# A change to a kernel

A Trainium2 kernel in raw Bass. Each change is traced through the code before it is run; then its result is given, and at the end why.

## The inputs

The reference program's inputs, by name, type and shape:

~~~text
x: float32 [2, 1024, 256]
ctx_1024: float32 [2, 154, 256]
fside_Bx16xSxS2_0: float32 [2, 16, 1024, 154]
mask_Bx16xSxS2_bk1: bool [2, 16, 1024, 154]
L0_attn_W_to: float32 [128, 256]
L0_attn_log_decay: float32 [64]
L0_attn_frequencies: float32 [64]
L0_attn_W_from: float32 [256, 128]
L0_attn_ln1_g: float32 [256]
L0_attn_ln1_b: float32 [256]
L0_attn_ln3_g: float32 [256]
L0_attn_ln3_b: float32 [256]
L0_attn_W_ffn1: float32 [1024, 256]
L0_attn_b_ffn1: float32 [1024]
L0_attn_W_ffn2: float32 [256, 1024]
L0_attn_b_ffn2: float32 [256]
L0_xattn_Wq: float32 [256, 256]
L0_xattn_bq: float32 [256]
L0_xattn_Wk: float32 [256, 256]
L0_xattn_bk: float32 [256]
L0_xattn_Wv: float32 [256, 256]
L0_xattn_bv: float32 [256]
L0_xattn_Wo: float32 [256, 256]
L0_xattn_bo: float32 [256]
L0_ffn_w1: float32 [1024, 256]
L0_ffn_conv_w: float32 [1024, 1, 3]
L0_ffn_conv_b: float32 [1024]
L0_ffn_w2: float32 [256, 1024]
L1_attn_Q: float32 [64, 256, 16]
L1_attn_K: float32 [64, 256, 16]
L1_attn_V: float32 [64, 256, 16]
L1_attn_W: float32 [256, 64, 16]
L1_xattn_q_weights: float32 [256, 16, 64]
L1_xattn_k_weights: float32 [256, 16, 64]
L1_xattn_v_weights: float32 [256, 16, 64]
L1_xattn_g_weights: float32 [256, 16, 64]
L1_xattn_g_bias: float32 [16, 64]
L1_xattn_o_weights: float32 [16, 64, 256]
L1_xattn_o_bias: float32 [256]
L1_ffn_w_gate: float32 [768, 256]
L1_ffn_w_up: float32 [768, 256]
L1_ffn_w_down: float32 [256, 768]
~~~

## The kernel

This version passes the check below. Parts that the changes do not touch are left out, as marked.

~~~python
from contextlib import ExitStack
import numpy as np
import concourse.bass as bass
from concourse import mybir
F32 = mybir.dt.float32
F32R = mybir.dt.float32r
BF16 = mybir.dt.bfloat16
U8 = mybir.dt.uint8
I16 = mybir.dt.int16
U16 = mybir.dt.uint16
ALU = mybir.AluOpType
ACT = mybir.ActivationFunctionType
AX = mybir.AxisListType
P = 128
B, S, D = 2, 1024, 256
N = B * S
NT = N // P
# ... lines 18 to 24 left out
EC = 8
# ... lines 26 to 33 left out
class Signals:
    def __init__(self, nc, ctx):
        self.nc, self.ctx, self.made = nc, ctx, {}
    def __call__(self, name):
        if name not in self.made:
            self.made[name] = self.ctx.enter_context(self.nc.semaphore(name.replace(".", "_")))
# ... lines 40 to 43 left out
    def wait_ge(self, name, value):
        if value > self.met.get(name, 0):
            self.met[name] = value
            self.eng.wait_ge(self.sem(name), value)
# ... lines 48 to 50 left out
    def add(self, *steps):
        for step in steps:
            kind = step[0]
            self.count[kind] = self.count.get(kind, 0) + 1
            self.number[step] = self.count[kind]
            self.steps.append(step)
# ... lines 57 to 155 left out
        bank, name, value = turn_room(k, L, T)
# ... lines 157 to 204 left out
        bank, half = turn_room(k, L, T)[0], net_half(L, T)
# ... lines 206 to 217 left out
def flips_tensor(e, w, k):
    sem = k.sem
    def flip(n):
        kind, srcs, dst, bank, by = k.flips[n]
# ... lines 222 to 226 left out
        if kind == "context":
            w.wait_ge("load.context", 32)
            w.wait_ge("ln.put", NT)
# ... lines 230 to 233 left out
        if kind == "w1i":
            w.wait_ge("identb", 1)
            w.wait_ge("tern.clip", 1)
            w.wait_ge("x.kept", len(k.ahead))
        if kind == "w2i":
            w.wait_ge("tern.clip", 2)
        if kind in ("qk", "v"):
            w.wait_ge("load." + kind, 32 if kind == "qk" else 16)
            w.wait_ge("t1.hb", EC * NT // 4)
            w.wait_ge("t1.tap", vector_chunk(NT // 4, 0))
            w.wait_ge("t1.xqT", NT // 2)
# ... lines 245 to 254 left out
        idn = k.identb if kind in ("w1i", "w2i") else k.ident
# ... lines 256 to 260 left out
    kind, srcs, dst, bank, by = k.flips[n]
    bank = k.room.get(("flip", n), (bank,))[0]
    return k.PS[:, bank, :] if srcs[0].dtype == F32 else k.PS[:, bank, :].bitcast(BF16), srcs[0].shape[0], srcs[0].shape[1]
def flip_source(k, n):
    kind, srcs, dst, bank, by = k.flips[n]
# ... lines 266 to 289 left out
def opening_tiles(k, sb, sc):
# ... lines 291 to 306 left out
    k.wj = sb("wj", [P, EC * D], scope=sc)
# ... lines 308 to 313 left out
    k.wr = [sb("t1", [P, EC * D], scope=sc), sb("t2", [P, DC * EC * P], scope=sc)]
    k.wi = [sb("t1i", [P, EC * D], BF16, scope=sc), sb("t2i", [P, DC * EC * P], BF16, scope=sc)]
def opening_order(k):
# ... lines 317 to 319 left out
    o.add(("open",), ("warm", 0))
    ahead, behind = [[(kind, 0, T0 + lane) for lane in range(LANES)] for T0 in (0, BT) for kind in ("stats",)]
    o.add(*ahead, *[("aggr", 0, T) for *_, T in ahead])
    for (*_, T), (*_, U) in zip(ahead, behind):
        o.add(("unit", 0, T), ("stats", 0, U), ("aggr", 0, U), ("turn", 0, T), ("warm", 1 + T), ("put", 0, T))
    for *_, U in behind:
        o.add(("unit", 0, U), ("turn", 0, U), ("warm", 1 + U), ("put", 0, U))
    o.add(("flip", 0), ("flip", 1), ("parameters",), ("coefficients",), ("spectrum", 0))
    o.meet()
def opening_sync(e, w, k):
    sem, a = k.sem, k.a
    def open_():
# ... lines 332 to 344 left out
        e.dma_start(k.wr[0][:, :].rearrange("p (c d) -> p c d", c=EC), a["L0_ffn_w1"].rearrange("(c p) d -> p c d", p=P)).then_inc(sem("load.ternary"), 16)
# ... lines 346 to 377 left out
def opening_vector(e, w, k):
    sem = k.sem
    def open_():
        w.wait_ge("zeroed", 2)
        e.tensor_copy(k.identb[:, :], k.ident[:, :]).then_inc(sem("identb"), 1)
# ... lines 383 to 441 left out
def opening_tensor(e, w, k):
    sem, at = k.sem, k.order.at
    def warm(n):
        w.wait_ge("zeroed", 2)
        w.wait_ge("blank", 1)
        blank = k.x0P["Wq"][:, 0, :]
        if n == 0:
            for _ in range(8):
                e.matmul(k.PS[:, 0, :], k.ident[:, :], blank, start=True, stop=True)
            return
        w.wait_ge("identb", 1)
        for _ in range(2):
            e.matmul(k.PS[:, 0, :], k.identb[:, :], blank.bitcast(BF16)[:, 0:512], start=True, stop=True)
# ... lines 455 to 463 left out
    return {"spectrum": spectrum, "warm": warm}
LAST = "ueueessnsunsnussnnnusuueununuennnnnssssssussusuueuuuut"
def recurrence_order(k):
# ... lines 467 to 485 left out
    k.x0flipped = sum(by == "scalar" for *_, by in k.flips)
    v = k.wi[0][:, :].rearrange("p (c d) -> p c d", c=EC)
# ... lines 488 to 491 left out
    for n, j in enumerate(range(0, EC, 2)):
        k.flip_of("w2i", [v[:, c, q * P:(q + 1) * P] for q in (j, j + 1) for c in range(DC)],
                  k.w2i[:, j:j + 2, :].rearrange("p q d -> p (q d)"), 6 + n % 2, "scalar")
    third = list(range(second[-1] + 1, len(k.flips)))
    k.flipped = sum(by == "scalar" for *_, by in k.flips)
# ... lines 497 to 542 left out
    needs["taps", 0] = [("put", 2, NT - 1)]
# ... lines 544 to 564 left out
GAPS = dict(value=26.5, piece=33.5, f0=3.5, f0l=8, sum1=14, shift1=6.5, turn1=4.5, up0=4.5, up=5.5, down0=6.5, down1=2, sum2=8.5, sum2l=17, shift2=6, turn2=16.5,
            turn2l=5, score=11, score1=2, top=18, top3=0.5, peak=7, mix=23, spread=11.5, normal=16.5, inv=0, back=0, out=3, sum3=18, shift3=33, r3=4.5)
# ... lines 567 to 585 left out
def network_chain(t):
# ... lines 587 to 591 left out
        for kind, wait in (*(beside if aside(L, t) else alone), ("put", 0)):
# ... lines 593 to 597 left out
    yield from norm(1, g["sum1"], g["shift1"], 0 if late else g["turn1"])
# ... lines 599 to 603 left out
def recurrence_vector(e, w, k):
    sem, at = k.sem, k.order.at
    def tern_scale():
        w.wait_ge("aside", 1)
        e.tensor_scalar(k.wsc[:, 2:4], k.PS[:, 0, 0:2], 1.0 / (D * EC * P), 1e-5, ALU.mult, ALU.max).then_inc(sem("tern.factor"), 1)
# ... lines 609 to 774 left out
def near_sums(T):
    g = GAPS
    yield g["mix"], ("n.mix", T)
    yield g["spread"], ("n.spread", T)
# ... lines 779 to 785 left out
        for kind, wait in (("sum", g["sum3"]), ("mean", 0), ("square", 0), ("root", 0), ("shift", g["shift3"]), ("side", 0)):
            yield wait, (kind, 3, T)
    else:
        for kind, wait in (("r", g["r3"]), ("stats", 0), ("aggr", 0), ("unit", 0)):
            yield wait, (kind, 3, T)
def near_tensor(e, w, k):
    sem, at, PS = k.sem, k.order.at, k.PS
# ... lines 793 to 805 left out
    def query(T):
# ... lines 807 to 810 left out
        for m in range(4):
            for c in range(DC):
                y = e.matmul(PS[:, 2 + n % 2, m * P:(m + 1) * P], k.x0P["Wq"][:, c, m * P:(m + 1) * P], k.XT[:, c, T * P:(T + 1) * P],
                             start=m == 0 and c == 0, stop=c == DC - 1, skip_group_check=True)
        y.then_inc(sem("n.query"), 1)
    def score(T, part):
# ... lines 817 to 823 left out
        for m in range(3) if part == 0 else (3,):
            for j in range(4):
                if part:
                    w.wait_ge("n.max", 16 * (n - 1) + 3 * (j + 1))
                y = e.matmul(PS[:, 4 + j, m % 3 * S2:(m % 3 + 1) * S2], k.nqT[32 * j:32 * j + 32, n % 2, m, :], k.nkT[32 * j:32 * j + 32, m, b, 0:S2],
                             start=True, stop=True, skip_group_check=True)
        y.then_inc(sem("n.score"), 1)
    def peak(T):
        n = at("n.query", T)
        w.wait_ge("n.max", 16 * n)
        for m in range(4):
            y = e.matmul(PS[:, 2 + n % 2, m * P:(m + 1) * P], k.nnm[:, m, :, :].rearrange("p j v -> p (j v)"), k.ident[:, :], start=False, stop=True, skip_group_check=True)
        y.then_inc(sem("n.peak"), 1)
    def turned(T):
        n, b = at("n.query", T), T // BT
        w.wait_ge("n.q", 2 * n)
        for m in range(4):
            for j in range(4):
                y = e.matmul(PS[:, 4 + j, m * P:(m + 1) * P], k.nkT[32 * j:32 * j + 32, m, b, 0:P], k.nqT[32 * j:32 * j + 32, n % 2, m, :],
                             start=True, stop=True, skip_group_check=True)
        y.then_inc(sem("n.turned"), 1)
        for m in range(4):
            for j in range(4):
                y = e.matmul(PS[32 * j:32 * j + 32, 2 + n % 2, m * P:(m + 1) * P], k.nkT[32 * j:32 * j + 32, m, b, P:P + 32], k.nqT[32 * j:32 * j + 32, n % 2, m, :],
                             start=True, stop=True, skip_group_check=True)
        y.then_inc(sem("n.turned"), 1)
    def mix(T):
# ... lines 851 to 854 left out
        for m in range(4):
            for j in range(4):
                e.matmul(PS[32 * j:32 * j + 32, 2 + n % 2, m * P:(m + 1) * P], k.nV[b][:, 4 * m + j, :], k.nPT[:, j, m * P:(m + 1) * P], start=m == 0, stop=False, skip_group_check=True)
        for m in range(4):
            y = e.matmul(PS[:, 2 + n % 2, m * P:(m + 1) * P], k.nVt[b][:, m, :, :].rearrange("p j v -> p (j v)"), k.nPt[:, m * P:(m + 1) * P],
                         start=False, stop=True, skip_group_check=True)
        y.then_inc(sem("n.mix"), 1)
    def spread(T):
# ... lines 863 to 866 left out
        y.then_inc(sem("n.spread"), 1)
# ... lines 868 to 882 left out
    return {"n.key": key, "n.value": value, "n.query": query, "n.score": score, "n.peak": peak, "n.turned": turned, "n.mix": mix, "n.spread": spread, "n.back": back, "n.out": out}
def near_scalar(e, w, k):
    sem, at, PS = k.sem, k.order.at, k.PS
# ... lines 886 to 891 left out
            y = e.activation(k.nqT[:, n % 2, m, :], PS[:, 2 + n % 2, m * P:(m + 1) * P], ACT.Identity, bias=k.x0qs[:, m:m + 1])
        y.then_inc(sem("n.q"), 1)
    def query(T):
        n = at("n.query", T)
        w.wait_ge("n.query", n)
        w.wait_ge("n.turned", 2 * (n - 2))
        queries(n)
    def peak(T):
        n = at("n.query", T)
        w.wait_ge("n.score", 2 * n)
        w.wait_ge("n.peak", n)
        queries(n)
    def turned(T):
        n = at("n.query", T)
        w.wait_ge("n.mix", n - 1)
        w.wait_ge("n.turned", 2 * n - 1)
        for j in range(4):
            e.activation(k.nPT[:, j, :], PS[:, 4 + j, :], ACT.Exp).then_inc(sem("n.exp"), 1)
        w.wait_ge("n.turned", 2 * n)
        e.activation(k.nPt[:, :], PS[:, 2 + n % 2, :], ACT.Exp).then_inc(sem("n.exp"), 1)
    def mix(T):
        n = at("n.query", T)
        w.wait_ge("n.mix", n)
        w.wait_ge("n.spread", n - 1)
        e.copy(k.nyS[:, :, :].rearrange("p m q -> p (m q)"), PS[:, 2 + n % 2, :]).then_inc(sem("n.yS"), 1)
    def back(T):
        n = at("n.query", T)
        w.wait_ge("n.back", n)
        w.wait_ge("n.out", n - 1)
        e.copy(k.nyT[:, :, :].rearrange("p c q -> p (c q)"), PS[:, 2 + n % 2, 0:D]).then_inc(sem("n.yT"), 1)
    return {"n.key": key, "n.query": query, "n.peak": peak, "n.turned": turned, "n.mix": mix, "n.back": back}
def near_vector(e, w, k):
    sem, at, PS = k.sem, k.order.at, k.PS
    def piece(b, i):
        w.wait_ge("n.value", b + 1)
        w.wait_ge("zero", 2)
        heads = lambda x: x.rearrange("p (h v) -> p h v", v=16)
        bv = heads(k.x0bv[:, :])
        if i == 0:
            e.tensor_tensor(k.nV[b][:, :, 0:16], heads(PS[:, 4 + b, 0:D]), bv, ALU.add)
            return
        j = i - 1
        y = e.tensor_tensor(k.nVt[b][32 * j:32 * j + KT, :, j, 0:16], heads(PS[0:KT, 4 + b, D:2 * D])[:, j:H:4, :], bv[0:KT, j:H:4, :], ALU.add)
        if i == 4:
            y.then_inc(sem("value.done"), 1)
    def top(T, i):
        n = at("n.query", T)
        m, j = (i % 3, i // 3) if i < 12 else (3, i - 12)
        w.wait_ge("n.peak", n - 1)
        w.wait_ge("n.score", 2 * n - (i < 12))
        e.tensor_reduce(k.nnm[:, m, j, 0:1], PS[:, 4 + j, m % 3 * S2:(m % 3 + 1) * S2], AX.X, ALU.max, negate=True).then_inc(sem("n.max"), 1)
    def inverse(T):
        n = at("n.query", T)
        w.wait_ge("n.spread", n)
        w.wait_ge("n.back", n - 1)
        e.reciprocal(k.nrl[:, :], PS[:, 2 + n % 2, :].rearrange("p (h v) -> p h v", v=32)[:, :, 16]).then_inc(sem("n.rl"), 1)
    def normal(T):
        n = at("n.query", T)
        own = PS[:, 2 + n % 2, :].rearrange("p (h v) -> p h v", v=32)
        w.wait_ge("n.rl", n)
        e.tensor_tensor(k.ny[:, :].rearrange("p (h v) -> p h v", v=16), own[:, :, 0:16], bass.AP(k.nrl, 0, [[H, P], [1, H], [0, 16]]), ALU.mult).then_inc(sem("n.y"), 1)
    def r(L, T):
        n = at("n.query", T)
        w.wait_ge("n.out", n)
        if aside(3, T - 1):
            w.wait_ge("ln.side", at("side", 3, T - 1))
        e.tensor_tensor(k.r4[:, lane_of(3, T), :], PS[:, 2 + n % 2, D:2 * D], k.xt(T), ALU.add).then_inc(sem("ln.r"), 1)
    return {"n.piece": piece, "n.top": top, "n.inverse": inverse, "n.normal": normal, "r3": r}
def ternary_tiles(k, sb, sc):
    k.hb = sb("hb", [P, B, EC, S + 2], scope=sc)
    k.cw = sb("cw", [P, EC, 4], scope=sc)
    k.s1 = sb("s1", [P, 2, 4, 4], scope=sc)
    k.s2 = sb("s2", [P, 2, 4, 4], scope=sc)
    k.tqT = sb("tqT", [P, 2, DC, 512], scope=sc)
    k.cv = sb("cv", [P, RING, 512], scope=sc)
    k.cd = sb("cd", [P, 2, 3, P], scope=sc)
    k.hs = sb("hs", [P, 2, 512, EC], scope=sc)
    k.mxt = sb("mxt", [P, 512], scope=sc)
    k.dg = sb("dg", [P, 4, P], scope=sc)
    k.rsb = sb("rsb", [P, 512], scope=sc)
# ... lines 972 to 977 stand in the diff
    return EC * 3 // 4 * u + j - j // 4
def chunk_of(n):
    u, r = divmod(n, EC * 3 // 4)
    return u, r + r // 3
def conv_slot(u, j):
    return EC * (u // 2 * 2 + 1) + j + 1 + (5 if u == 3 else u % 2 if by_tensor(j) else 0)
def ternary_begin():
    yield 0, ("taps", 0)
    yield 1, ("t1.steps", 0)
    for kind in ("t1.scale", "t1.round"):
        for T in range(4):
            yield 0 if T else 1, (kind, T)
    yield 1, ("t1.turn", 0, 0)
    yield 0, ("t1.turn", 0, 1)
def ternary_order(k):
    o = k.order
    blocks = NT // 4
    slots = {}
    def put(n, *steps):
        slots.setdefault(n, []).extend(steps)
    k.raw = [x[0:64, :] for x in (k.hb[:, 0, :, :].rearrange("p j s -> p (j s)")[:, 0:D * H], k.hb[:, 0, :, :].rearrange("p j s -> p (j s)")[:, D * H:2 * D * H],
                                  k.hb[:, 1, :, :].rearrange("p j s -> p (j s)")[:, 0:D * H])]
    n0 = len(k.flips)
    for m in range(3):
        v = k.raw[m].rearrange("q (d h) -> q h d", h=H)
        for c in range(DC):
            for hf in range(2):
                k.flip_of(("qk", "qk", "v")[m], [v[:, hf * 8 + q, c * P:(c + 1) * P] for q in range(8)], (m, c, hf), len(k.flips) % 3, "scalar")
    o.add(("taps", 1), ("t2.diagonals",))
    for u in range(blocks):
        for j in range(EC):
            put(conv_slot(u, j) + 1, ("t2.silu", u, j))
    for u in range(blocks):
        for j in range(EC):
            put(EC * u + j, ("t1.mm", u, j))
    for u in range(blocks):
        for j in range(EC):
            put(conv_slot(u, j), ("t2.conv", u, j))
    for u in range(blocks):
        n, across = ((18, 19), (19, 22), (34, 35), (39, 40))[u]
        put(n, ("t2.max", u))
        put(across, ("t2.across", u))
        put(across + 1, ("t2.steps", u), ("t2.diag", u))
        put(across + 2, ("t2.spread", u))
        for i, T in enumerate(range(4 * u, 4 * u + 4)):
            m = across + 3 + u % 2 - u // 3 + i
            put(m, ("t2.scale", T), ("t2.round", T))
            put(m + 1, ("t2.mm", T))
            put(m + 2, ("r", 4, T), ("stats", 4, T), ("aggr", 4, T))
            put(m + 3, ("unit", 4, T))
            put(m + 4, ("turn", 4, T), ("put", 4, T))
    for u in range(1, blocks):
        n = EC * (u - 1)
        put(n, ("t1.steps", u))
        for i, T in enumerate(range(4 * u, 4 * u + 4)):
            put(n + 1 + i, ("t1.scale", T))
            put(n + 2 + i, ("t1.round", T))
        put(n + 4, ("t1.turn", u, 0))
        put(n + 6, ("t1.turn", u, 1))
    n = EC * blocks + 2
    put(EC * 2 + 3, ("causal_load", 0))
    put(EC * 4 + 3, ("causal_load", 1))
    for i in range(12):
        put(n + 4 + (i // 2 if i < 8 else i // 2 + 1), ("flip", n0 + i))
    for kind, m in (("cq", 8), ("ck", 11), ("cv", 13)):
# ... lines 1043 to 1048 stand in the diff
    k.room["cv", 0, 0] = (7, "c.k", 1)
    k.first = {kind: sum(k.flips[x[1]][4] == "scalar" for x in o.steps if x[0] == "flip" and x[1] < n0 + 4 * i + 4) for i, kind in enumerate(("cq", "ck", "cv"))}
    convs = [x[1:] for x in o.steps if x[0] == "t2.conv"]
    k.conv_pe = [x for x in convs if by_tensor(x[1])]
    k.conv_dve = [x for x in convs if not by_tensor(x[1])]
    for T in range(NT):
        k.room["turn", 4, T] = (6, "ln.put", o.at("put", 4, T) - 1)
def ternary_vector(e, w, k):
    sem, at, PS = k.sem, k.order.at, k.PS
    def small(name, u, s, src, weight):
        e.tensor_reduce(s[:, 0, :], src, AX.X, ALU.max, apply_absolute_value=True).then_inc(sem(name), 1)
        w.wait_ge(name, 5 * u + 1)
        e.tensor_scalar(s[:, 0, :], s[:, 0, :], 1e-5, None, ALU.max).then_inc(sem(name), 1)
        w.wait_ge(name, 5 * u + 2)
        e.reciprocal(s[:, 1, :], s[:, 0, :]).then_inc(sem(name), 1)
        e.tensor_scalar(s[:, 3, :], s[:, 0, :], weight, 1.0 / 127.0, ALU.mult, ALU.mult).then_inc(sem(name), 1)
        w.wait_ge(name, 5 * u + 3)
        e.tensor_scalar(s[:, 2, :], s[:, 1, :], 127.0, None, ALU.mult).then_inc(sem(name), 1)
    def steps1(u):
        if u == 0:
            w.wait_ge("rec.out", BT)
        for T in range(4 * u, 4 * u + 4):
            if aside(3, T):
                w.wait_ge("ln.side", at("side", 3, T))
            else:
                w.wait_ge("ln.unit", at("unit", 3, T))
        small("t1.small", u, k.s1[:, u % 2, :, :], k.X[:, 4 * u * D:4 * (u + 1) * D].rearrange("p (t d) -> p t d", t=4), k.wsc[:, 2:3])
    def round1(T):
        w.wait_ge("t1.scale", T + 1)
        e.tensor_scalar(k.xs4[:, T % 4, :], k.xs4[:, T % 4, :], MAGIC, k.s1[:, T // 4 % 2, 3, T % 4:T % 4 + 1], ALU.subtract, ALU.mult).then_inc(sem("t1.round"), 1)
    def diagonals():
        w.wait_ge("load.ternary", 64)
        for q in range(2):
            for n in range(3):
                y = e.tensor_scalar(k.cd[:, q, n, :], k.ident[:, :], k.cw[:, 4 * q + 3, n:n + 1], None, ALU.mult)
        y.then_inc(sem("t2.diagonals"), 1)
    def conv(u, j):
        if by_tensor(j):
            return
        n = vector_chunk(u, j)
        y = k.cv[:, n % RING, :]
        w.wait_ge("zero", 3 + u // 2)
        w.wait_ge("t1.tap", n + 1)
        e.scalar_tensor_tensor(y, tap(k, u, j, 0), k.cw[:, j, 0:1], y, ALU.mult, ALU.add).then_inc(sem("t2.taps"), 1)
        w.wait_ge("t2.taps", 2 * k.conv_dve.index((u, j)) + 1)
        if u % 2 == 0:
            w.wait_ge("t1.hb", EC * (u + 1) + j + 1)
        e.scalar_tensor_tensor(y, tap(k, u, j, 2), k.cw[:, j, 2:3], y, ALU.mult, ALU.add).then_inc(sem("t2.taps"), 1)
    def most(u):
        w.wait_ge("t2.silu", at("t2.silu", u, EC - 1))
        w.wait_ge("t2.across", u)
        e.tensor_reduce(k.mxt[:, :], k.hs[:, u % 2, :, :], AX.X, ALU.max, apply_absolute_value=True).then_inc(sem("t2.max"), 1)
    def steps2(u):
        w.wait_ge("t2.across", u + 1)
        small("t2.small", u, k.s2[:, u % 2, :, :], PS[:, 3, :].rearrange("p (t q) -> p t q", t=4), k.wsc[:, 3:4])
    def diag(u):
        w.wait_ge("t2.small", 5 * (u + 1))
        w.wait_ge("t2.spread", u)
        inverse = bass.AP(k.s2, (u % 2 * 4 + 2) * 4, [[32, P], [1, 4], [0, P]])
        e.tensor_tensor(k.dg[:, :, :], bass.AP(k.ident, 0, [[P, P], [0, 4], [1, P]]), inverse, ALU.mult).then_inc(sem("t2.diag"), 1)
    def scale2(T):
        u, q = T // 4, T % 4
        w.wait_ge("t2.rsb", u + 1)
        w.wait_ge("t2.round", T - 1)
        e.tensor_tensor(k.hm_[:, T % 2, :, :], k.hs[:, u % 2, q * P:(q + 1) * P, :], bass.AP(k.rsb, q * P, [[512, P], [1, P], [0, EC]]), ALU.mult).then_inc(sem("t2.scale"), 1)
    def round2(T):
        w.wait_ge("t2.scale", T + 1)
        w.wait_ge("t2.mm", T - 1)
        e.tensor_scalar(k.hq[:, T % 2, :, :], k.hm_[:, T % 2, :, :], MAGIC, MAGIC, ALU.add, ALU.subtract).then_inc(sem("t2.round"), 1)
    def r(L, T):
        w.wait_ge("t2.mm", T + 1)
        e.scalar_tensor_tensor(k.r4[:, T % 2, :], PS[:, 4 + T % 2, 0:D], k.s2[:, T // 4 % 2, 3, T % 4:T % 4 + 1], k.xt(T), ALU.mult, ALU.add).then_inc(sem("ln.r"), 1)
    return {"t1.steps": steps1, "t1.round": round1, "t2.diagonals": diagonals, "t2.conv": conv, "t2.max": most, "t2.steps": steps2, "t2.diag": diag, "t2.scale": scale2, "t2.round": round2, "r4": r}
def tap(k, u, j, n):
    return k.hb[:, u // 2, j, u % 2 * 512 + n:u % 2 * 512 + n + 512]
def ternary_tensor(e, w, k):
    sem, at, PS = k.sem, k.order.at, k.PS
    def turn1(u, hf):
        w.wait_ge("t1.round", 4 * u + 2 * hf + 2)
        w.wait_ge("t1.xqT", at("t1.turn", u, hf) - 1)
        if u:
            w.wait_ge("ln.r", at("r", 3, NT - 1))
        for c in range(DC):
            for q in range(2):
                m = e.transpose(PS[:, 2 if u else 1, (2 * c + q) * P:(2 * c + q + 1) * P], k.xs4[:, 2 * hf + q, c * P:(c + 1) * P], k.ident[:, :])
        m.then_inc(sem("t1.turn"), 1)
    def mm1(u, j):
        n = EC * u + j + 1
        w.wait_ge("t1.xqT", 2 * u + 2)
        if n > 2:
            w.wait_ge("t1.hb", n - 2)
            before = divmod(n - 3, EC)
            if not by_tensor(before[1]):
                w.wait_ge("t1.tap", vector_chunk(*before) + 1)
        for c in range(DC):
            m = e.matmul(PS[:, n % 2, :], k.w1f[:, c, j * P:(j + 1) * P], k.tqT[:, u % 2, c, :], start=c == 0, stop=c == DC - 1)
        m.then_inc(sem("t1.mm"), 1)
    def conv(u, j):
        if not by_tensor(j):
            return
        w.wait_ge("zero", 3 + u // 2)
        w.wait_ge("t2.diagonals", 1)
        w.wait_ge("t1.hb", EC * (u + (u + 1) % 2) + j + 1)
        n = k.conv_pe.index((u, j))
        if n:
            w.wait_ge("t2.silu", at("t2.silu", *k.conv_pe[n - 1]))
        for n in range(3):
            m = e.matmul(PS[:, 7, :], k.cd[:, j // 4, n, :], tap(k, u, j, n), start=n == 0, stop=n == 2)
        m.then_inc(sem("t2.conv"), 1)
    def across(u):
        w.wait_ge("t2.max", u + 1)
        w.wait_ge("t2.rsb", u)
        for q in range(4):
            m = e.transpose(PS[:, 3, q * P:(q + 1) * P], k.mxt[:, q * P:(q + 1) * P], k.ident[:, :])
        m.then_inc(sem("t2.across"), 1)
# ... lines 1164 to 1169 stand in the diff
            w.wait_ge("ln.r", at("r", 4, T - 2))
# ... lines 1171 to 1177 stand in the diff
        if b:
            return
        w.wait_ge("net.from", 2 * BT)
        e.dma_start(k.cw[:, :, 0:3], a["L0_ffn_conv_w"].rearrange("(c p) o t -> p c (o t)", p=P)).then_inc(sem("load.ternary"), 16)
        e.dma_start(k.cw[:, :, 3], a["L0_ffn_conv_b"].rearrange("(c p) -> p c", p=P)).then_inc(sem("load.ternary"), 16)
    def scale1(T):
        u = T // 4
        w.wait_ge("t1.small", 5 * (u + 1))
        if u:
            w.wait_ge("t1.turn", at("t1.turn", u - 1, T % 4 // 2))
        e.activation(k.xs4[:, T % 4, :], k.xt(T), ACT.Identity, scale=k.s1[:, u % 2, 2, T % 4:T % 4 + 1], bias=k.magic[:, 0:1]).then_inc(sem("t1.scale"), 1)
    def turn1(u, hf):
        w.wait_ge("t1.turn", at("t1.turn", u, hf))
        if u >= 2:
            w.wait_ge("t1.mm", EC * (u - 1))
        e.copy(k.tqT[:, u % 2, :, hf * 256:(hf + 1) * 256], PS[:, 2 if u else 1, :].rearrange("p (c q) -> p c q", c=DC)).then_inc(sem("t1.xqT"), 1)
    def mm1(u, j):
        n = EC * u + j + 1
        w.wait_ge("load.ternary", 64)
        w.wait_ge("t1.mm", n)
        e.copy(tap(k, u, j, 1), PS[:, n % 2, :]).then_inc(sem("t1.hb"), 1)
        if by_tensor(j):
            return
        v = vector_chunk(u, j)
        if v >= RING:
            w.wait_ge("t2.silu", at("t2.silu", *chunk_of(v - RING)))
        e.activation(k.cv[:, v % RING, :], PS[:, n % 2, :], ACT.Identity, scale=k.cw[:, j, 1:2], bias=k.cw[:, j, 3:4]).then_inc(sem("t1.tap"), 1)
    def silu(u, j):
        dst = k.hs[:, u % 2, :, j]
        if u >= 2:
            w.wait_ge("t2.scale", 4 * (u - 1))
        if by_tensor(j):
            w.wait_ge("t2.conv", k.conv_pe.index((u, j)) + 1)
            e.activation(dst, PS[:, 7, :], ACT.Silu, bias=k.cw[:, j, 3:4]).then_inc(sem("t2.silu"), 1)
        else:
            v = vector_chunk(u, j)
            w.wait_ge("t2.taps", 2 * k.conv_dve.index((u, j)) + 2)
            e.activation(dst, k.cv[:, v % RING, :], ACT.Silu).then_inc(sem("t2.silu"), 1)
    def spread(u):
        w.wait_ge("t2.spread", u + 1)
        w.wait_ge("t2.scale", 4 * u)
        e.copy(k.rsb[:, :], PS[:, 3, :]).then_inc(sem("t2.rsb"), 1)
    return {"taps": taps, "t1.scale": scale1, "t1.turn": turn1, "t1.mm": mm1, "t2.silu": silu, "t2.spread": spread}
def ternary_pool(e, w, k):
    sem = k.sem
    def taps(b):
        w.wait_ge("net.down", 2 * BT)
        if b:
            w.wait_ge("n.mix", NT)
        e.memset(k.hb[:, b, :, 0:S + 2:S + 1], 0.0).then_inc(sem("zero"), 1)
    return {"taps": taps}
def causal_tiles(k, sb, sc, inner):
    k.YT = sb("YT", [P, HP, S], scope=sc)
    k.WzT = sb("WzT", [P, HP, D], scope=sc)
    k.fsrc = sb("fsrc", [P, 3 * IC * D], scope=sc)
    k.fraw = {n: k.fsrc[:, i * IC * D:(i + 1) * IC * D] for i, n in enumerate(("gate", "up", "down"))}
    k.cmask = sb("cmask", [P, P], scope=inner)
    k.cm0 = sb("cm0", [P, 2, 4], scope=inner)
    k.cnm = sb("cnm", [P, 2, 4], scope=inner)
    k.cl = sb("cl", [P, 2, 4], scope=inner)
    k.crl = sb("crl", [P, 2, 4], scope=inner)
    k.fam = sb("fam", [P, 16], scope=inner)
    k.fs = sb("fs", [P, 16], scope=inner)
    k.wqkv = [sb(f"w{n}T", [P, DC, H * 64], scope=inner) for n in "qkv"]
    for n, (kind, srcs, dst, bank, by) in enumerate(k.flips):
        if kind in ("qk", "v"):
            k.flips[n] = (kind, srcs, k.wqkv[dst[0]][:, dst[1], dst[2] * 512:(dst[2] + 1) * 512], bank, by)
    k.wz = k.YT[:, 6:8, :]
    k.wzp = [t[:, :, :].rearrange("p n d -> p (n d)") for t in (k.r4, k.xs4)]
    k.qT = [sb(f"qT{s}", [P, S], scope=inner) for s in range(2)]
    k.kT = [sb(f"kT{s}", [P, S], scope=inner) for s in range(2)]
    k.V = [sb(f"V{s}", [P, BT, P], scope=inner) for s in range(2)]
    k.px = [sb(f"px{s}", [P, 2, S], scope=inner) for s in range(2)]
    k.pT = [sb(f"pT{s}", [P, 2 * BT, P], scope=inner) for s in range(2)]
def causal_order(k):
    o = k.order
    n0 = len(k.flips)
    for n, p in enumerate(range(0, HP, 2)):
        k.flip_of("wz", [k.wzp[c][:, q * P:(q + 1) * P] for q in (p, p + 1) for c in range(DC)],
                  k.WzT[:, p:p + 2, :].rearrange("p q d -> p (q d)"), 4 + n % 2, ("vector", "scalar")[n % 2])
# ... lines 1258 to 1260 left out
    beside = [[] for _ in rounds]
# ... lines 1262 to 1321 left out
def tail_order(k):
# ... lines 1323 to 1338 left out
    chains = [[[("zout", T)], [("r", 5, T), ("stats", 5, T), ("aggr", 5, T)], [("unit", 5, T), ("turn", 5, T), ("put", 5, T)]] for T in range(BT, NT)]
    rounds = len(chains) + 2
    for n in range(rounds):
        o.add(*[step for i, chain in enumerate(chains) if 0 <= n - i < 3 for step in chain[n - i]])
        for _ in range(len(extra) * (n + 1) // rounds - len(extra) * n // rounds):
            o.add(*extra[_ + len(extra) * n // rounds])
    for T in range(BT, NT):
# ... lines 1346 to 1361 left out
        self.before = [sum(len(x) for x in self.tiles[:n]) for n in range(len(self.tiles) + 1)]
# ... lines 1363 to 1376 left out
def causal_groups(n):
    blocks = [(h, t, j) for h in (1, 0) for t, (_, qt) in enumerate(causal_rounds()[n]) for j in range(qt + 1)]
    return [blocks[i:i + 4] for i in range(0, len(blocks), 4)]
def causal_tensor(e, w, k):
    sem, at, PS, rounds = k.sem, k.order.at, k.PS, Rounds()
    def cq(u, blk):
        b, pair = u // HP, u % HP
        bank, name, value = k.room["cq", u, blk]
# ... lines 1385 to 1393 left out
        bank, name, value = k.room["ck", u, blk]
# ... lines 1395 to 1403 left out
        bank, name, value = k.room["cv", u, hf]
# ... lines 1405 to 1413 left out
    def cs(n):
        for t, u, qt, start in rounds.places(n):
# ... lines 1416 to 1418 left out
            for lo in [c0] + ([512] if c0 < 512 < c1 else []):
                hi = min(c1, (lo // 512 + 1) * 512)
                for h in range(2):
# ... lines 1422 to 1424 left out
                    y = e.matmul(PS[:, 2 * h + lo // 512, lo % 512:lo % 512 + hi - lo], k.qT[u % 2][rows_, qt * P:(qt + 1) * P], k.kT[u % 2][rows_, lo - c0:hi - c0],
                                 start=True, stop=True, skip_group_check=True)
                    if hi == c1:
                        y.then_inc(sem("c.score"), 1)
    def ct(n):
        starts = [start for *_, start in rounds.places(n)]
# ... lines 1431 to 1437 left out
    def cp(n):
        for i in range(len(causal_groups(n))):
            by, m, _ = k.piece["ct", n, i]
            w.wait_ge("c.pT." + by, m)
        w.wait_ge("c.y", n)
        for t, u, qt, start in rounds.places(n):
            w.wait_ge("c.v", at("cv", u, qt // 4))
            c = causal_column(n, t) * P
            for j in range(qt + 1):
                for h in range(2):
                    y = e.matmul(PS[h * 64:(h + 1) * 64, 6, c:c + P], k.V[u % 2][:, j, h * 64:(h + 1) * 64], k.pT[n % 2][:, (1 - h) * BT + start + j, :],
                                 start=j == 0, stop=j == qt, skip_group_check=True)
        y.then_inc(sem("c.pv"), 1)
    def zout(T):
        t, bank = T % BT, TAIL_BANKS[T % LANES]
# ... lines 1453 to 1464 left out
def causal_scalar(e, w, k):
    sem, at, PS, rounds = k.sem, k.order.at, k.PS, Rounds()
    def cq(u, blk):
        w.wait_ge("c.qmm", at("cq", u, blk))
        w.wait_ge("t2.conv", len(k.conv_pe))
# ... lines 1470 to 1491 left out
    def turned(n, i):
        group, (_, _, m) = causal_groups(n)[i], k.piece["ct", n, i]
# ... lines 1494 to 1508 left out
def causal_vector(e, w, k):
    sem, at, PS, rounds = k.sem, k.order.at, k.PS, Rounds()
# ... lines 1511 to 1522 left out
    earlier = {}
# ... lines 1524 to 1537 left out
    def ct(n):
        group, (_, _, m) = causal_groups(n)[2], k.piece["ct", n, 2]
# ... lines 1540 to 1572 left out
def causal_sync(e, w, k):
    sem, a = k.sem, k.a
    def load(part):
        if part < 2:
            w.wait_ge("t2.silu", k.order.at("t2.silu", *((1, EC - 1), (3, 3))[part]))
# ... lines 1578 to 1612 left out
def cross_order(k):
    o = k.order
    o.add(("x.clear",), ("x.fetch", 1), ("x.query", 0, 0), ("x.query", 0, 1))
    for g in range(NT + 1):
        new, old = g < NT, g > 0
# ... lines 1618 to 1632 left out
            o.add(("turn", 6, g - 2), ("put", 6, g - 2), ("f.tile", g - 2))
        if old:
            o.add(("x.mix", g - 1, 0), ("x.mix", g - 1, 1))
        if g + 1 < NT:
# ... lines 1637 to 1641 left out
        if g + 2 < NT:
            o.add(("x.fetch", g + 2))
    T = NT - 1
# ... lines 1645 to 1656 left out
def cross_tensor(e, w, k):
    sem, at, PS = k.sem, k.order.at, k.PS
# ... lines 1659 to 1664 left out
        bank = kept("x.key", m)
# ... lines 1666 to 1671 left out
        bank = kept("x.value", b, p0)
# ... lines 1673 to 1677 left out
        bank = kept("x.tail", p0)
# ... lines 1679 to 1693 left out
        bank, name, value = k.xroom["x.query", g, hf]
        w.wait_ge(name, value)
        project("q", g, hf, bank).then_inc(sem("x.query"), 1)
    def score(g, n):
        b = g // BT
        w.wait_ge("x.qT", at("x.query", g, 1))
        for h in range(GROUP * n, min(H, GROUP * (n + 1))):
# ... lines 1701 to 1703 left out
            y = e.matmul(PS[:, bank, c], k.xqT[r0:r0 + 64, m, :], k.xkT[r0:r0 + 64, m, b * S2:(b + 1) * S2], start=True, stop=True, skip_group_check=True)
        y.then_inc(sem("x.score"), 1)
    def turn(g, n):
        bank, name, value = k.xroom["x.turn", g, n]
# ... lines 1708 to 1714 left out
        bank, name, value = k.xroom["x.gate", g, hf]
        w.wait_ge(name, value)
        project("g", g, hf, bank).then_inc(sem("x.gate"), 1)
    def mix(g, tail):
        b = g // BT
        banks = [k.xroom["x.mix", g, n][0] for n in range(2)]
        if tail:
            for m in range(HP):
                r0 = m % 2 * 64
                y = e.matmul(PS[:, banks[m % 2], m // 2 * P:(m // 2 + 1) * P], k.xVt[b][r0:r0 + 64, m, :], k.xPT[r0:r0 + 64, 16 + m // 2, :],
                             start=False, stop=True, skip_group_check=True)
# ... lines 1726 to 1731 left out
        for m in range(HP):
            for j in range(2):
                h = m * 2 + j
                e.matmul(PS[j * 64:(j + 1) * 64, banks[m % 2], m // 2 * P:(m // 2 + 1) * P], k.xV[b][:, h * 64:(h + 1) * 64], k.xPT[:, h, :],
                         start=m < 2, stop=False, skip_group_check=True)
# ... lines 1737 to 1746 left out
    sem, at, PS = k.sem, k.order.at, k.PS
# ... lines 1748 to 1776 left out
        bank = k.xroom["x.gate", g, hf][0]
# ... lines 1778 to 1786 left out
    sem, at, PS = k.sem, k.order.at, k.PS
# ... lines 1788 to 1880 left out
def swiglu_order(k):
# ... lines 1882 to 1884 left out
    def project(s, v):
        return [*[("f.mm", s, v, m) for m in range(HALF)], ("f.max", s, v)]
# ... lines 1887 to 1912 left out
    chains = [[("f.round", T), ("f.down", T), ("r", 7, T), ("stats", 7, T), ("aggr", 7, T), ("unit", 7, T), ("store", T)] for T in range(NT)]
    late = (0, 1, 2, 2, 2, 3, 3)
    for n in range(NT + late[-1]):
        o.add(*[step for T in range(NT) for step, gap in zip(chains[T], late) if T + gap == n])
# ... lines 1917 to 1919 left out
def swiglu_sync(e, w, k):
# ... lines 1921 to 1924 left out
    def end():
        for lane in range(LANES):
            w.wait_ge(f"store{lane}", 16 * NT // LANES)
    return {"store": store, "end": end}
SCALES = (2, 4, 6, 11, 15)
def swiglu_vector(e, w, k):
    sem, at, PS = k.sem, k.order.at, k.PS
# ... lines 1932 to 1958 left out
    def acc(n):
        if n == 0:
            w.wait_ge("f.tile", NT)
# ... lines 1962 to 2021 left out
def swiglu_tensor(e, w, k):
    sem, at, PS = k.sem, k.order.at, k.PS
# ... lines 2024 to 2030 left out
    def mm(h, v, m):
        n, i, m = at("f.mm", h, v, m), v // 2, v % 2 * HALF + m
# ... lines 2033 to 2036 left out
        x.then_inc(sem("f.mm"), 1)
# ... lines 2038 to 2045 left out
    return {"f.gm": gm, "f.step": step, "f.mm": mm, "f.down": down}
def swiglu_scalar(e, w, k):
    sem, at, PS = k.sem, k.order.at, k.PS
# ... lines 2049 to 2054 left out
    def mm(h, v, m):
        n, i, m = at("f.mm", h, v, m), v // 2, v % 2 * HALF + m
        w.wait_ge("f.mm", n)
# ... lines 2058 to 2078 left out
    return {"f.in": input_, "f.mm": mm, "f.even": even, "f.up": up_, "f.second": second, "f.round": round_}
# ... lines 2080 to 2109 left out
def build(nc, a, out):
    ctx = ExitStack()
    with ctx:
# ... lines 2113 to 2118 left out
        k.PS = ctx.enter_context(nc.psum_tensor("PS", [P, 8, 512], F32))
        k.X = sb("X", [P, NT * D])
# ... lines 2121 to 2132 left out
        k.identb = sb("identb", [P, P], BF16)
# ... lines 2134 to 2140 left out
        k.w1f = sb("w1f", [P, DC, EC * P], scope=early)
        k.w2i = sb("w2i", [P, EC, D], BF16, scope=early)
# ... lines 2143 to 2156 left out
        k.xam = sb("xam", [P, NT])
# ... lines 2158 to 2218 left out
~~~

## The check

Each version is built for the chip and then run in the instruction-level simulator with its race detector on. The run must end, and the outputs must be finite and agree with the reference within bounds. A version can fail by a data race, a semaphore race, a deadlock, NaN or inf, wrong values, a read of memory that it has not written, or a refusal by the build. The simulator fills memory that was never written with NaN and refuses most reads of bytes that still belong to an earlier tile.

## Change 1, to the kernel above

~~~diff
--- before.py
+++ after.py
@@ -972,6 +972,7 @@
     k.hm_ = sb("hm_", [P, WIDE, P, EC], scope=sc)
     k.hq = sb("hq", [P, WIDE, P, EC], BF16, scope=sc)
 RING = 9
+WARM = range(33, 38)
 def by_tensor(j):
     return j % 4 == 3
 def vector_chunk(u, j):
@@ -1043,6 +1044,8 @@
         put(n + m, (kind, 0, 0))
     for n in sorted(slots):
         o.add(*slots[n])
+        if n in WARM:
+            o.add(("t.warm", n))
     o.meet()
     k.room["cq", 0, 0] = (7, "t2.silu", o.at("t2.silu", 3, EC - 1))
     k.room["ck", 0, 0] = (7, "c.q", 1)
@@ -1164,6 +1167,11 @@
     def spread(u):
         w.wait_ge("t2.diag", u + 1)
         e.matmul(PS[:, 3, :], k.ones[:, :], k.dg[:, :, :].rearrange("p t q -> p (t q)"), start=True, stop=True).then_inc(sem("t2.spread"), 1)
+    def warm(n):
+        w.wait_ge("t1.hb", EC * NT // 4 - 1)
+        w.wait_ge("t1.tap", vector_chunk(NT // 4 - 1, EC - 2) + 1)
+        for _ in range(8):
+            e.matmul(PS[:, 1, 0:D], k.identb[:, :], k.w2i[:, 0, :], start=True, stop=True, skip_group_check=True)
     def mm2(T):
         w.wait_ge("t2.round", T + 1)
         if T >= 2:
@@ -1171,7 +1179,7 @@
         for j in range(EC):
             m = e.matmul(PS[:, 4 + T % 2, 0:D], k.hq[:, T % 2, :, j], k.w2i[:, j, :], start=j == 0, stop=j == EC - 1)
         m.then_inc(sem("t2.mm"), 1)
-    return {"t1.turn": turn1, "t1.mm": mm1, "t2.conv": conv, "t2.across": across, "t2.spread": spread, "t2.mm": mm2}
+    return {"t1.turn": turn1, "t1.mm": mm1, "t2.conv": conv, "t2.across": across, "t2.spread": spread, "t2.mm": mm2, "t.warm": warm}
 def ternary_scalar(e, w, k):
     sem, at, a, PS = k.sem, k.order.at, k.a, k.PS
     def taps(b):
~~~

### Trace

1. Hunks in order.
 - `WARM = range(33, 38)`: a module constant holding slots 33 to 37.
 - `ternary_order`: after the steps of each such slot, `o.add(("t.warm", n))`.
 - `warm(n)` in `ternary_tensor`: two waits (`t1.hb`, `t1.tap`), then eight matmuls reading `k.identb` and `k.w2i[:, 0, :]` and writing `PS[:, 1, 0:D]`, which is bank 1, 256 columns. No increment.
 - The returned dict gains `"t.warm"`.

2. Do the slots exist? EC = 8 and NT = 16, so blocks = 4. `conv_slot(3, j)` = 8·3 + j + 1 + 5 = 30 to 37, and `put(conv_slot(u, j), ("t2.conv", u, j))` fills 33 to 37. Five steps are added, numbered 33 to 37, each key unique. Only the tensor dict shown names "t.warm". The order's dispatch is left out. The loop variable `n` is not read after the loop; the later lines use `n0`.

3. Wait values. `EC * NT // 4 - 1` = 31. `vector_chunk(3, 6)` = 6·3 + 6 − 1 = 23, so the tap wait is 24. ScalarE increments `t1.hb` once per chunk, 32 in total, and `t1.tap` once for each of 6·4 = 24 vector chunks. Both targets are reachable. Each has one incrementing engine, so no two different increments compete for the value.

4. Who holds bank 1 before slot 33? `mm1(u, j)` writes `PS[:, n % 2, :]` with n = 8u + j + 1. (3,6) is n = 31, bank 1; (3,7) is n = 32, bank 0. Bank 1 is read by `e.copy(tap(k, u, j, 1), PS[:, n % 2, :])`, which makes `t1.hb` 31, and by the `k.cv` activation, which makes `t1.tap` 24, since j = 6 is not `by_tensor`. Waiting for 31 alone does not cover the activation; the second wait does. Chunk 32 may still be read by ScalarE while warm runs, but that is bank 0.

5. Other readers of bank 1 nearby? `turn1` uses bank 1 only at u = 0; its copy into `tqT` precedes the `mm1` writes of that bank, since `mm1` waits for `t1.xqT`. In the printed ternary steps, across and spread use bank 3, mm2 banks 4 and 5, conv bank 7, layer-4 turns bank 6. None is bank 1.

6. After warm: could a flip's result be overwritten? The qkv flips use `len(k.flips) % 3`, so banks 0 to 2. They sit at `n + 4 + ...` with n = 34, so slot 38 first; the last warm closes slot 37. Both writers are on TensorE, and the Trainium skill's TensorE page states that matmuls start and complete in program order. A flip's reader waits for a flip that comes after every warm matmul. Eight 64-column transposes fill all 512 columns, so nothing of warm remains there. The `start=True` clearing affects only bank 1, where no accumulation group is open: n = 31 finished with `stop` before `t1.hb` reached 31.

7. Are the operands written? `identb` is bf16 [128, 128], awaited by TensorE at the opening (`w.wait_ge("identb", 1)`). `w2i` is bf16 [P, 8, 256]; its slice is 128×256. Both operands are bf16 and the fp32 output of 1 KiB fits in a bank. Does `w2i` arrive before slot 33? For u = 0, across = 19, so m = 22 and `t2.mm` 0 stands at slot 23: TensorE already reads all eight j of `w2i` there. Warm needs no readiness beyond that.

8. Does a later tile take `w2i` while warm reads it? mm2 for T = 15 comes later: across 40, m = 40 + 3 + 1 − 1 + 3 = 46, mm at 47. Its `t2.mm` increment follows all warm reads in order, so a reuse that honours mm2 honours warm too.

9. Can warm(33) wait for ever? ScalarE's `t1.mm` (3,6) is at slot 30. Its tap, v = 23 ≥ 9, waits for the silu of `chunk_of(14)` = (2,2), at slot 28, needing VectorE's conv at slot 27. All precede slot 33, and none needs TensorE work after warm.

10. `w.met` caching: warm records 31 and 24. The flip later asks `t1.hb` 32, above 31, so it is emitted; its tap request of `vector_chunk(4, 0)` = 24 is truly already met.

11. Nothing found breaks. The riskiest access is the write to bank 1 beside ScalarE's second read of chunk 31; `w.wait_ge("t1.tap", vector_chunk(NT // 4 - 1, EC - 2) + 1)` closes it. The forecast is a pass, with only the unseen dispatch of the new key left open.

Verdict before the run: it passes the check (chance of passing: 93 in 100).

### Result

The version passed the check. It also gave the right result on a Trainium2 chip.

## Why change 1 passed

A near version failed with a data race:

~~~text
PsumBankConflict: PSUM bank conflict (core 0): PE WRITE(PS) and the earlier DVE READ(PS) both use PSUM bank 4, partitions 0-31, and nothing orders them: the earlier instruction is DVE instruction #2582 and engine PE is only synchronized with DVE instructions through #2581.
[cut]
~~~

From that version to this one:

~~~diff
--- before.py
+++ after.py
@@ -973,5 +973,5 @@
     k.hq = sb("hq", [P, WIDE, P, EC], BF16, scope=sc)
 RING = 9
-WARM = range(31, 45)
+WARM = range(33, 38)
 def by_tensor(j):
     return j % 4 == 3
@@ -1169,6 +1169,8 @@
         e.matmul(PS[:, 3, :], k.ones[:, :], k.dg[:, :, :].rearrange("p t q -> p (t q)"), start=True, stop=True).then_inc(sem("t2.spread"), 1)
     def warm(n):
-        for _ in range(4):
-            e.matmul(PS[:, 4, D:2 * D], k.identb[:, :], k.w2i[:, 0, :], start=True, stop=True, skip_group_check=True)
+        w.wait_ge("t1.hb", EC * NT // 4 - 1)
+        w.wait_ge("t1.tap", vector_chunk(NT // 4 - 1, EC - 2) + 1)
+        for _ in range(8):
+            e.matmul(PS[:, 1, 0:D], k.identb[:, :], k.w2i[:, 0, :], start=True, stop=True, skip_group_check=True)
     def mm2(T):
         w.wait_ge("t2.round", T + 1)
~~~

The write that could most easily have broken is `PS[:, 1, 0:D]`. Chunk (3, 6) is n = 31, in bank 1, and ScalarE reads that bank twice: `e.copy(tap(k, u, j, 1), PS[:, n % 2, :])`, then the `k.cv` activation. The copy is covered by a wait for `t1.hb`: TensorE's `conv` (2, 7), in slot 32, has already waited for 32, so warm's 31 emits no wait of its own. The line `w.wait_ge("t1.tap", vector_chunk(NT // 4 - 1, EC - 2) + 1)`, a wait for 24, covers the activation. The last warm is in slot 37. The earliest qkv flips, which take banks 0 to 2, are in slot 38, behind it on the same queue.

The near version wrote `PS[:, 4, D:2 * D]` with no wait, from slot 31 on. Even T put `mm2` in bank 4, and VectorE's `r` reads `PS[:, 4 + T % 2, 0:D]`. The likely pair is warm in slot 31 and `r` of T = 6, in slot 30. The message gives bank 4, a VectorE read, and synchronization only through #2581, one short of #2582.

The columns are disjoint, yet the message names the bank, and the Trainium skill's PSUM page says the same: two engines collide by bank and quadrant, not by address. The changed bank removes the VectorE reader, and the waits for `t1.hb` and `t1.tap` order the ScalarE readers.

The trace in hindsight. Step 4 decided it: it found both ScalarE reads of bank 1 and a wait that covers each. Step 5 separated bank 1 from banks 4 and 5, the place where the near version failed, and step 6 placed the flips after the last warm. Recounted, `conv_slot(3, j)` runs 30 to 37, `vector_chunk(3, 6)` is 23 and `chunk_of(14)` is (2, 2). Step 10 is false about `t1.hb`: `t2.conv` (2, 7) is on TensorE in slot 32 and waits for 8·(2 + 1) + 7 + 1 = 32, so `met` holds 32 before the first warm, warm's 31 is neither emitted nor recorded, and the flip's 32 is not emitted either. For the same reason step 4 is wrong that chunk 32 may still be read while warm runs: its only reader is the copy that makes `t1.hb` 32. Neither slip touches the verdict, since the wait for `t1.tap` 24 is new and is emitted.

Steps 2 and 11 left the dispatch of "t.warm" open; the run that ended correctly shows that the new key breaks nothing there. Step 8 stayed conditional, since the code that reuses the bytes of `w2i` is left out; the simulator run raised no fault there. The chip's result was right as well.

To carry over. When filler matmuls are added to a PSUM bank, list every reader and writer of the whole bank on other engines, disjoint columns included, and check that a wait covers the last access of each before the write, and that later users of the bank come after the last filler, on TensorE's queue or behind a wait.
